# A change to a kernel

A Trainium2 kernel in Tile. Each change is traced through the code before it is run; then its result is given, and at the end why.

## The inputs

From the reference program:

~~~python
kernel_name = 'mk_metaformer_d2_conv_nchw128_e9d46f'
~~~

The reference program's inputs, by name, type and shape:

~~~text
x: float32 [4, 128, 64, 64]
L0_conv_Wq: float32 [128, 128]
L0_conv_bq: float32 [128]
L0_conv_Wk: float32 [128, 128]
L0_conv_bk: float32 [128]
L0_conv_Wv: float32 [128, 128]
L0_conv_bv: float32 [128]
L0_conv_Wo: float32 [128, 128]
L0_conv_bo: float32 [128]
L0_conv_off_dw_w: float32 [32, 1, 7, 7]
L0_conv_off_dw_b: float32 [32]
L0_conv_ln_w: float32 [32]
L0_conv_ln_b: float32 [32]
L0_conv_off_pw_w: float32 [2, 32]
L0_conv_rpe_w: float32 [128, 1, 3, 3]
L0_conv_rpe_b: float32 [128]
L0_ffn_W: float32 [128, 128]
L0_ffn_V: float32 [128, 128]
L0_ffn_gamma: float32 [128]
L0_ffn_beta: float32 [128]
L1_conv_W_in: float32 [8, 128, 512]
L1_conv_conv_w: float32 [8, 256, 4]
L1_conv_conv_b: float32 [8, 256]
L1_conv_W_xproj: float32 [8, 256, 40]
L1_conv_W_dt: float32 [8, 8, 256]
L1_conv_b_dt: float32 [8, 256]
L1_conv_A_log: float32 [8, 256, 16]
L1_conv_D_skip: float32 [8, 256]
L1_conv_W_out: float32 [8, 256, 128]
L1_conv_rms_w: float32 [8, 128]
L1_ffn_gate_w: float32 [64, 128]
L1_ffn_gate_b: float32 [64]
L1_ffn_weight1: float32 [64, 129, 512]
L1_ffn_weight2: float32 [64, 513, 128]
~~~

## The kernel

This version passes the check below. Parts that the changes do not touch are left out, as marked.

~~~python
from contextlib import ExitStack
import concourse.bass as bass
import concourse.tile as tile
from concourse import mybir
from concourse._compat import with_exitstack
from concourse.masks import make_identity
F32 = mybir.dt.float32
AF = mybir.ActivationFunctionType
ALU = mybir.AluOpType
AX = mybir.AxisListType
EXP_LN = "natural_log_exp_and_others"
PSUM = bass.MemoryType.PSUM
DRAM = bass.MemoryType.DRAM
P = 128
B = 4
H = W = 64
L = H * W
G = 4
HD = P // G
K = 7
BLK = 512
ROWS = BLK // W
NBLK = L // BLK
TC = 16
KR, KC = ROWS + K - 1, TC + K - 1
NKEY = KR * KC
CH_ROWS = (5, 5, 4)
CHK = CH_ROWS[0] * KC
NPAD = len(CH_ROWS) * CHK
DEPTH = 8
NH = 2
DI = NH * P
# ... lines 33 to 42 stand in the diff
RT = 128
V_BQ, V_BK, V_BV, V_BO, V_DWB, V_LNW, V_LNB, V_RPEB, V_GAMMA, V_BETA, V_GATEB, V_N = range(12)
class Ops:
    def __init__(self, nc, const):
        self.nc = nc
        self.ident = const.tile([P, P], F32, name="ident")
        make_identity(nc, self.ident)
        self.avg = const.tile([P, P], F32, name="avg")
        nc.vector.memset(self.avg, 1.0 / P)
        self.one = const.tile([P, 1], F32, name="one")
        nc.vector.memset(self.one, 1.0)
        self.eps5 = const.tile([P, 1], F32, name="eps5")
        nc.vector.memset(self.eps5, 1e-5)
        self.eps6 = const.tile([P, 1], F32, name="eps6")
        nc.vector.memset(self.eps6, 1e-6)
    def rstd(self, out, var, eps):
        self.nc.scalar.activation(out, var, AF.Ln, bias=eps)
        self.nc.scalar.activation(out, out, AF.Exp, scale=-0.5)
    def norm(self, out, x, n, avg, eps, work, psum, tag="mm"):
        nc = self.nc
        mean = psum.tile([P, n], F32, tag=tag, name="mean")
        nc.tensor.matmul(mean, avg, x, start=True, stop=True)
        xm = work.tile([P, n], F32, tag="xm", name="xm")
        nc.vector.tensor_tensor(xm, x, mean, ALU.subtract)
        sq = work.tile([P, n], F32, tag="sq", name="sq")
        nc.gpsimd.tensor_tensor(sq, xm, xm, ALU.mult)
        var = psum.tile([P, n], F32, tag=tag, name="var")
        nc.tensor.matmul(var, avg, sq, start=True, stop=True)
        r = work.tile([P, n], F32, tag="rstd", name="rstd")
        self.rstd(r, var, eps)
        shape = list(out.shape)
        if len(shape) == 3:
            xm = xm.rearrange("p (a b) -> p a b", a=shape[1])
            r = r.rearrange("p (a b) -> p a b", a=shape[1])
        nc.gpsimd.tensor_tensor(out, xm, r, ALU.mult)
def rows(ap, a=ROWS):
    return ap.rearrange("p (a b) -> p a b", a=a)
def conv_layer(tc, ops, I, x1_d, wx_d, stats):
    nc = tc.nc
    with ExitStack() as ctx:
        c = ctx.enter_context(tc.tile_pool(name="l0c", bufs=1))
        big = ctx.enter_context(tc.tile_pool(name="l0big", bufs=1))
        w = ctx.enter_context(tc.tile_pool(name="l0w", bufs=2))
        ps = ctx.enter_context(tc.tile_pool(name="l0ps", bufs=3, space=PSUM))
        ps_l = ctx.enter_context(tc.tile_pool(name="l0psl", bufs=2, space=PSUM))
        ps_t = ctx.enter_context(tc.tile_pool(name="l0pst", bufs=2, space=PSUM))
        ps_a = ctx.enter_context(tc.tile_pool(name="l0psa", bufs=1, space=PSUM))
        vec = c.tile([P, V_N], F32, name="vec")
        nc.sync.dma_start(out=vec, in_=I["vec"])
        proj = c.tile([P, 5, P], F32, name="proj")
        nc.sync.dma_start(out=proj, in_=I["proj"])
        wq, wk, wv, wo, wf = (proj[:, i, :] for i in range(5))
        dww = c.tile([P, K * K], F32, name="dww")
        nc.sync.dma_start(out=dww, in_=I["dw"])
        rpe = c.tile([P, 9], F32, name="rpe")
        nc.sync.dma_start(out=rpe, in_=I["rpe"])
        offw = c.tile([P, 2, P], F32, name="offw")
        nc.sync.dma_start(out=offw, in_=I["offw"])
        mask = c.tile([P, 9, NKEY], F32, name="mask")
        nc.sync.dma_start(out=mask, in_=I["mask"])
# ... lines 103 to 109 left out
        for t in range(9):
            nc.vector.tensor_scalar(rwo[:, t, :], wo, rpe[:, t : t + 1], None, ALU.mult)
# ... lines 112 to 115 left out
        scale = HD**-0.5
        for b in range(B):
# ... lines 118 to 120 left out
            qp = big.tile([P, H + 6, W + 6], F32, tag="qp", name="qp", bufs=2)
# ... lines 122 to 128 left out
            for i in range(NBLK):
                r = i * ROWS
                xb = w.tile([P, BLK], F32, tag="xb", name="xb")
                nc.sync.dma_start(out=xb, in_=I["x"][:, b, i * BLK : (i + 1) * BLK])
                ops.norm(xn[:, r : r + ROWS, 0:W], xb, BLK, ops.avg, ops.eps6, w, ps)
                pq = ps.tile([P, BLK], F32, tag="mm", name="pq")
                nc.tensor.matmul(rows(pq), wq, xn[:, r : r + ROWS, 0:W], start=True, stop=True)
                nc.scalar.activation(
                    qp[:, r + 3 : r + 3 + ROWS, 3 : W + 3], rows(pq), AF.Identity, bias=col(V_BQ)
                )
                nc.vector.tensor_scalar(
# ... lines 140 to 143 left out
                    ALU.add,
                )
            for i in range(NBLK):
                r = i * ROWS
                acc = w.tile([P, BLK], F32, tag="acc", name="acc")
                nc.vector.tensor_scalar(
                    rows(acc), qp[:, r : r + ROWS, 0:W], dww[:, 0:1], col(V_DWB), ALU.mult, ALU.add
                )
                for t in range(1, K * K):
                    dy, dx = divmod(t, K)
                    nc.vector.scalar_tensor_tensor(
# ... lines 155 to 158 left out
                        ALU.mult,
                        ALU.add,
                    )
                on = w.tile([P, BLK], F32, tag="on", name="on")
                ops.norm(on, acc, BLK, gavg, ops.eps6, w, ps)
                nc.scalar.activation(on, on, AF.Gelu, bias=col(V_LNB), scale=col(V_LNW))
                frac = []
                for ax in range(2):
                    po = ps.tile([P, BLK], F32, tag="mm", name="po")
                    nc.tensor.matmul(po, offw[:, ax, :], on, start=True, stop=True)
                    f = w.tile([P, BLK], F32, tag=f"frac{ax}", name="f")
                    nc.scalar.activation(f, po, AF.Tanh)
                    nc.gpsimd.tensor_scalar(f, f, 0.5, 0.5, ALU.mult, ALU.add)
# ... lines 172 to 174 left out
                for dy, eng in ((0, nc.gpsimd), (1, nc.vector)):
# ... lines 176 to 178 left out
                    eng.tensor_tensor(rows(t), right, left, ALU.subtract)
                    eng.tensor_tensor(rows(t), rows(t), fx, ALU.mult)
                    eng.tensor_tensor(rows(t), rows(t), left, ALU.add)
# ... lines 182 to 192 left out
            for i in range(NBLK):
# ... lines 194 to 196 left out
                for j in range(W // TC):
# ... lines 198 to 211 left out
                    last = CH_ROWS[2] * KC
# ... lines 213 to 216 left out
                    for g in range(G):
# ... lines 218 to 226 left out
                        lg = w.tile([P, NKEY], F32, tag="lg", name="lg")
                        nc.vector.tensor_tensor(lg, pl, mask[:, m, :], ALU.add)
                        nc.vector.tensor_reduce(
                            top[:, g : g + 1], lg, AX.X, ALU.max, negate=True
                        )
                        nc.gpsimd.tensor_scalar(
                            top[:, g : g + 1], top[:, g : g + 1], scale, None, ALU.mult
# ... lines 234 to 236 left out
                        nc.scalar.activation(
                            ex[:, 0:NKEY],
                            lg,
                            AF.Exp,
                            bias=top[:, g : g + 1],
                            scale=scale,
                            accum_out=tot[:, g : g + 1],
                        )
                        pt = ps_t.tile([P, 3, P], F32, tag="tr", name="pt")
                        for n in range(3):
                            nc.tensor.transpose(
                                pt[:CHK, n, :], ex[:, n * CHK : (n + 1) * CHK], ops.ident
                            )
                        at = w.tile([P, 3, P], F32, tag="at", name="at")
                        nc.scalar.copy(at[:CHK], pt[:CHK])
                        for n, nr in enumerate(CH_ROWS):
                            nc.tensor.matmul(
                                pa[:, ch],
                                at[: nr * KC, n, :],
# ... lines 256 to 261 left out
                    nc.vector.tensor_tensor(
                        att.rearrange("p (g d) -> p g d", g=G),
                        pa.rearrange("p (g d) -> p g d", g=G),
                        tot.unsqueeze(2).to_broadcast([P, G, HD]),
                        ALU.mult,
                    )
                    pt = ps_t.tile([P, 3, P], F32, tag="tr", name="pt")
                    nc.tensor.transpose(pt[:, 0, :], att, ops.ident)
                    nc.vector.tensor_scalar(
                        sblk[:, :, j * TC : (j + 1) * TC],
                        pt[:, 0, :].rearrange("p (a b) -> p a b", a=ROWS),
                        col(V_RPEB),
                        None,
                        ALU.add,
                    )
                po = ps.tile([P, BLK], F32, tag="mm", name="po")
                nc.tensor.matmul(
                    po, wo, sblk.rearrange("p a b -> p (a b)"), start=True, stop=False
                )
                for t in range(9):
                    dy, dx = divmod(t, 3)
                    nc.tensor.matmul(
                        rows(po),
# ... lines 285 to 289 left out
                here = (slice(None), b, slice(i * BLK, (i + 1) * BLK))
                xr = w.tile([P, BLK], F32, tag="xb", name="xr")
                nc.sync.dma_start(out=xr, in_=I["x"][here])
                x1 = w.tile([P, BLK], F32, tag="x1", name="x1")
                nc.vector.scalar_tensor_tensor(x1, po, col(V_BO), xr, ALU.add, ALU.add)
                nc.sync.dma_start(out=x1_d[here], in_=x1)
                tn = w.tile([P, BLK], F32, tag="on", name="tn")
                ops.norm(tn, x1, BLK, ops.avg, ops.eps5, w, ps)
                pw = ps.tile([P, BLK], F32, tag="mm", name="pw")
                nc.tensor.matmul(pw, wf, tn, start=True, stop=True)
                wx = w.tile([P, BLK], F32, tag="wx", name="wx")
                nc.scalar.copy(wx, pw)
                nc.vector.bn_stats(stats[:, b * NBLK + i, :], wx)
                nc.sync.dma_start(out=wx_d[here], in_=wx)
def recurrence(tc, ops, I, stats, wx_d, x1_d, x2_d):
    nc = tc.nc
    with ExitStack() as ctx:
        c = ctx.enter_context(tc.tile_pool(name="rc", bufs=1))
        w = ctx.enter_context(tc.tile_pool(name="rw", bufs=3))
        ps = ctx.enter_context(tc.tile_pool(name="rps", bufs=2, space=PSUM))
        vt = c.tile([P, P], F32, name="vt")
        nc.sync.dma_start(out=vt, in_=I["V"])
        vec = c.tile([P, V_N], F32, name="vec")
        nc.sync.dma_start(out=vec, in_=I["vec"])
        mv = c.tile([P, 2], F32, name="mv")
        nc.vector.bn_aggr(mv, stats.rearrange("p n s -> p (n s)"))
        sc = c.tile([P, 1], F32, name="sc")
        ops.rstd(sc, mv[:, 1:2], ops.eps5)
        nc.vector.tensor_tensor(sc, sc, vec[:, V_GAMMA : V_GAMMA + 1], ALU.mult)
        sh = c.tile([P, 1], F32, name="sh")
        nc.vector.tensor_tensor(sh, mv[:, 0:1], sc, ALU.mult)
        nc.vector.tensor_tensor(sh, vec[:, V_BETA : V_BETA + 1], sh, ALU.subtract)
        y0 = c.tile([P, B], F32, name="y0")
        nc.vector.memset(y0, 0.0)
        before = y0
        for n in range(L // RT):
            here = (slice(None), slice(None), slice(n * RT, (n + 1) * RT))
            wx = w.tile([P, B, RT], F32, tag="wx", name="wx")
            nc.sync.dma_start(out=wx, in_=wx_d[here])
            x1 = w.tile([P, B, RT], F32, tag="x1", name="x1")
            nc.sync.dma_start(out=x1, in_=x1_d[here])
            nc.vector.tensor_scalar(wx, wx, sc, sh, ALU.mult, ALU.add)
            p = ps.tile([P, RT, B], F32, tag="p", name="p")
            nc.tensor.matmul(
                p, ops.ident, wx.rearrange("p b t -> p t b"), start=True, stop=False,
                skip_group_check=True,
            )
            y = w.tile([P, RT, B], F32, tag="y", name="y")
            for t in range(RT):
                nc.tensor.matmul(
                    p[:, t, :], vt, before, start=False, stop=True, skip_group_check=True
                )
                nc.scalar.activation(y[:, t, :], p[:, t, :], AF.Sigmoid)
                before = y[:, t, :]
            nc.gpsimd.tensor_tensor(x1, x1, y.rearrange("p t b -> p b t"), ALU.add)
            nc.sync.dma_start(out=x2_d[here], in_=x1)
W_CONV, W_D, W_MADE = 0, DC * DI, DC * DI + NH * P
W_Z, W_X, W_DT, W_OUT, W_GIVEN = 0, DI, DI + NH * P, 2 * DI + NH * P, 2 * DI + 2 * NH * P
def mamba_weights(tc, ops, I, made_d):
    nc = tc.nc
    with tc.tile_pool(name="mw", bufs=2) as w:
        skip = w.tile([P, DEPTH, NH], F32, name="skip", bufs=1)
        nc.sync.dma_start(out=skip, in_=I["m_skip"])
        for l in range(DEPTH):
            wi = w.tile([P, DI], F32, tag="wi", name="wi")
            nc.sync.dma_start(out=wi, in_=I["m_in"][l])
            taps = w.tile([P, DC, DI], F32, tag="taps", name="taps")
            nc.sync.dma_start(out=taps, in_=I["m_taps"][l].partition_broadcast(P))
            made = w.tile([P, W_MADE], F32, tag="made", name="made")
            for t in range(DC):
                nc.gpsimd.tensor_tensor(
                    made[:, W_CONV + t * DI : W_CONV + (t + 1) * DI], wi, taps[:, t, :], ALU.mult
                )
            for h in range(NH):
                nc.vector.tensor_scalar(
                    made[:, W_D + h * P : W_D + (h + 1) * P],
                    ops.ident,
                    skip[:, l, h : h + 1],
                    None,
# ... lines 369 to 386 stand in the diff
        nc.sync.dma_start(out=bdt, in_=I["m_bdt"])
        rmsw = c.tile([P, DEPTH], F32, name="rmsw")
        nc.sync.dma_start(out=rmsw, in_=I["m_rms"])
        A = c.tile([P, DEPTH, NH, NS], F32, name="A")
# ... lines 391 to 557 stand in the diff
    with ExitStack() as ctx:
        c = ctx.enter_context(tc.tile_pool(name="ec", bufs=1))
        big = ctx.enter_context(tc.tile_pool(name="eb", bufs=1))
        w = ctx.enter_context(tc.tile_pool(name="ew", bufs=2))
        wt = ctx.enter_context(tc.tile_pool(name="ewt", bufs=4))
        ps = ctx.enter_context(tc.tile_pool(name="eps", bufs=4, space=PSUM))
        ps_t = ctx.enter_context(tc.tile_pool(name="epst", bufs=2, space=PSUM))
        gate = c.tile([P, 2, P], F32, name="gate")
        nc.sync.dma_start(out=gate, in_=I["gate"])
        vec = c.tile([P, V_N], F32, name="vec")
        nc.sync.dma_start(out=vec, in_=I["vec"])
        b1 = c.tile([P, NHC, E], F32, name="b1")
        nc.sync.dma_start(out=b1, in_=I["b1"])
        b2 = c.tile([P, E], F32, name="b2")
        nc.sync.dma_start(out=b2, in_=I["b2"])
        pooled = c.tile([P, E, B], F32, name="pooled")
        picks = [big.tile([P, L], F32, name=f"pick{i}") for i in range(B // 2)]
        for pr in range(B // 2):
            lg = big.tile([P, L], F32, tag="lg", name="lg")
            tok = [big.tile([P, NT, P], F32, tag=f"tok{i}", name="tok") for i in range(2)]
            for i in range(NBLK):
                pg = ps.tile([P, BLK], F32, tag="pg", name="pg", bufs=2)
                for k in range(2):
                    x3 = w.tile([P, BLK], F32, tag="x3", name="x3")
                    nc.sync.dma_start(
                        out=x3, in_=x3_d[:, 2 * pr + k, i * BLK : (i + 1) * BLK]
                    )
                    t = w.tile([P, BLK], F32, tag="t", name="t")
                    ops.norm(t, x3, BLK, ops.avg, ops.eps5, w, ps, tag="mm")
                    nc.tensor.matmul(pg, gate[:, k, :], t, start=k == 0, stop=k == 1)
                    pt = ps_t.tile([P, 4, P], F32, tag="pt", name="pt")
                    for n in range(4):
                        nc.tensor.transpose(pt[:, n, :], t[:, n * P : (n + 1) * P], ops.ident)
                    nc.scalar.copy(tok[k][:, 4 * i : 4 * i + 4, :], pt)
                nc.vector.tensor_scalar(
                    lg[:, i * BLK : (i + 1) * BLK], pg, vec[:, V_GATEB : V_GATEB + 1], None, ALU.add
                )
            top = w.tile([P, 8], F32, tag="top", name="top")
            nc.vector.max(out=top, in_=lg)
            neg = w.tile([P, 1], F32, tag="neg", name="neg")
            nc.vector.tensor_scalar(neg, top[:, 0:1], -1.0, None, ALU.mult)
            tot = w.tile([P, 1], F32, tag="tot", name="tot")
            nc.scalar.activation(lg, lg, AF.Exp, bias=neg, accum_out=tot)
            nc.vector.reciprocal(tot, tot)
            nc.vector.tensor_scalar(lg, lg, tot, None, ALU.mult)
            best = w.tile([P, 8], F32, tag="best", name="best")
            nc.vector.max(out=best, in_=lg)
            rest = big.tile([P, L], F32, tag="rest", name="rest")
            nc.vector.match_replace(out=rest, in_to_replace=best, in_values=lg, imm_value=0.0)
            nc.gpsimd.tensor_tensor(picks[pr], lg, rest, ALU.subtract)
            pk = big.tile([P, NT, P], F32, tag="pk", name="pk")
            for q in range(NT // 4):
                pt = ps_t.tile([P, 4, P], F32, tag="pt", name="pt")
                for n in range(4):
                    o = (4 * q + n) * P
                    nc.tensor.transpose(pt[:, n, :], picks[pr][:, o : o + P], ops.ident)
                nc.scalar.copy(pk[:, 4 * q : 4 * q + 4, :], pt)
            for k in range(2):
                pp = ps.tile([P, E], F32, tag="mm", name="pp")
# ... lines 617 to 622 left out
        ohT = c.tile([P, B, E], F32, name="ohT")
        NE = 16
        for q in range(E // NE):
            ph = ps.tile([P, NE, NHC, B], F32, tag="mm", name="ph")
            for n in range(NE):
                e = q * NE + n
                w1 = wt.tile([P, HID], F32, tag="w1", name="w1")
                nc.sync.dma_start(out=w1, in_=I["w1"][e, 0:P, :])
                for k in range(NHC):
                    nc.tensor.matmul(
                        ph[:, n, k, :], w1[:, k * P : (k + 1) * P], pooled[:, e, :],
                        start=True, stop=True,
                    )
            hid = w.tile([P, NE, NHC, B], F32, tag="hid", name="hid")
            for k in range(NHC):
                nc.vector.tensor_tensor(
                    hid[:, :, k, :],
                    ph[:, :, k, :],
                    b1[:, k, q * NE : (q + 1) * NE].unsqueeze(2).to_broadcast([P, NE, B]),
                    ALU.add,
                )
            nc.scalar.activation(hid, hid, AF.Gelu)
            po = ps.tile([P, NE, B], F32, tag="mm", name="po")
            for n in range(NE):
                e = q * NE + n
                w2 = wt.tile([P, NHC, P], F32, tag="w2", name="w2")
                nc.sync.dma_start(
                    out=w2, in_=I["w2"][e, 0:HID, :].rearrange("(k p) o -> p k o", p=P)
                )
                for k in range(NHC):
                    nc.tensor.matmul(
                        po[:, n, :], w2[:, k, :], hid[:, n, k, :],
                        start=k == 0, stop=k == NHC - 1,
                    )
            for b in range(B):
                nc.vector.tensor_tensor(
                    ohT[:, b, q * NE : (q + 1) * NE], po[:, :, b], b2[:, q * NE : (q + 1) * NE],
                    ALU.add,
                )
        for pr in range(B // 2):
            pt = ps_t.tile([P, 4, P], F32, tag="pt", name="pt")
            nc.tensor.transpose(
                pt[:, 0, :], ohT[:, 2 * pr : 2 * pr + 2, :].rearrange("p b e -> p (b e)"), ops.ident
            )
            for k in range(2):
                b = 2 * pr + k
                oh = w.tile([P, P], F32, tag="oh", name="oh")
                nc.vector.memset(oh, 0.0)
                nc.vector.tensor_copy(oh[k * E : (k + 1) * E, :], pt[k * E : (k + 1) * E, 0, :])
                for i in range(NBLK):
                    here = (slice(None), b, slice(i * BLK, (i + 1) * BLK))
                    po = ps.tile([P, BLK], F32, tag="mm", name="po")
                    nc.tensor.matmul(
                        po, oh, picks[pr][:, i * BLK : (i + 1) * BLK], start=True, stop=True
                    )
                    x3 = w.tile([P, BLK], F32, tag="x3", name="x3")
                    nc.sync.dma_start(out=x3, in_=x3_d[here])
                    nc.vector.tensor_tensor(x3, x3, po, ALU.add)
                    nc.sync.dma_start(out=out[here], in_=x3)
@with_exitstack
def tile_kernel(ctx: ExitStack, tc: tile.TileContext, I, out):
    nc = tc.nc
    const = ctx.enter_context(tc.tile_pool(name="const", bufs=1))
    dram = ctx.enter_context(tc.tile_pool(name="scratch", bufs=1, space=DRAM))
    nc.scalar.preload_act_table_set(EXP_LN)
    ops = Ops(nc, const)
    stats = const.tile([P, B * NBLK, 6], F32, name="stats")
    x1_d = dram.tile([P, B, L], F32, name="x1_d")
    x2_d = dram.tile([P, B, L], F32, name="x2_d")
    x3_d = dram.tile([P, B, L], F32, name="x3_d")
    wx_d = dram.tile([P, B, L], F32, name="wx_d")
    made_d = dram.tile([DEPTH, P, W_MADE], F32, name="made_d")
# ... lines 695 to 701 stand in the diff
    def seen(first, count, window, size):
        start = min(max(first - K // 2, 0), size - window)
        q = np.arange(first, first + count)
        k = np.arange(start, start + window)
        lo = np.clip(q - K // 2, 0, size - K)[:, None]
        return (k[None] >= lo) & (k[None] < lo + K)
    r = [seen(f, ROWS, KR, H) for f in (0, ROWS, H - ROWS)]
    c = [seen(f, TC, KC, W) for f in (0, TC, W - TC)]
    m = np.stack([np.einsum("ak,bl->abkl", x, y).reshape(P, NKEY) for x in r for y in c], axis=1)
    return np.where(m, np.float32(0), np.float32(-1e30)).astype(np.float32)
def layouts(a):
    import numpy as np
    def halves(v):
        return np.moveaxis(v.reshape(DEPTH, NH, P, *v.shape[2:]), 2, 0)
    f = {k: np.asarray(v) for k, v in a.items()}
    o = {}
    o["x"] = f["x"].reshape(B, P, L).transpose(1, 0, 2)
    o["proj"] = np.stack(
        [f[n].T for n in ("L0_conv_Wq", "L0_conv_Wk", "L0_conv_Wv", "L0_conv_Wo", "L0_ffn_W")],
        axis=1,
    )
    o["V"] = f["L0_ffn_V"].T
    vec = [f[f"L0_conv_b{n}"] for n in "qkvo"]
    vec += [np.tile(f[f"L0_conv_{n}"], G) for n in ("off_dw_b", "ln_w", "ln_b")]
    vec += [f["L0_conv_rpe_b"], f["L0_ffn_gamma"], f["L0_ffn_beta"], np.tile(f["L1_ffn_gate_b"], 2)]
    o["vec"] = np.stack(vec, axis=1)
    o["dw"] = np.tile(f["L0_conv_off_dw_w"].reshape(HD, K * K), (G, 1))
    o["rpe"] = f["L0_conv_rpe_w"].reshape(P, 9)
    offw = np.zeros((P, 2, P), np.float32)
    for g in range(G):
        ch = slice(g * HD, (g + 1) * HD)
# ... lines 733 to 736 left out
    o["m_in"] = w_in[:, :, :DI]
    o["m_taps"] = f["L1_conv_conv_w"].transpose(0, 2, 1)
    given = np.zeros((DEPTH, P, W_GIVEN), np.float32)
    given[:, :, W_Z : W_Z + DI] = w_in[:, :, DI:]
    for h in range(NH):
        ch = slice(h * P, (h + 1) * P)
        given[:, :, W_X + h * P : W_X + h * P + RK + 2 * NS] = f["L1_conv_W_xproj"][:, ch]
        given[:, :, W_OUT + h * P : W_OUT + (h + 1) * P] = f["L1_conv_W_out"][:, ch]
    given[:, :RK, W_DT : W_DT + DI] = f["L1_conv_W_dt"]
    o["m_given"] = given
# ... lines 747 to 751 left out
    gate = np.zeros((P, 2, P), np.float32)
    gate[:, 0, :E] = f["L1_ffn_gate_w"].T
    gate[:, 1, E:] = f["L1_ffn_gate_w"].T
    o["gate"] = gate
    o["w1"] = f["L1_ffn_weight1"]
# ... lines 757 to 760 left out
def kernel(**inputs):
# ... lines 762 to 764 left out
    arrays, I = {}, {}
    for name, a in layouts(inputs).items():
        arrays[f"in_{name}_dram"] = a
        I[name] = nc.dram_tensor(f"in_{name}_dram", a.shape, F32, kind="ExternalInput").ap()
    out = nc.dram_tensor("out_dram", (P, B, L), F32, kind="ExternalOutput").ap()
    with tile.TileContext(nc) as tc:
        tile_kernel(tc, I, out)
    r = run_bass_kernel_spmd(nc, [arrays], core_ids=[0])
    return r.results[0]["out_dram"].transpose(1, 0, 2).reshape(B, P, H, W)
~~~

## The check

Each version is built for the chip and then run in the instruction-level simulator with its race detector on. The run must end, and the outputs must be finite and agree with the reference within bounds. A version can fail by a data race, a semaphore race, a deadlock, NaN or inf, wrong values, a read of memory that it has not written, or a refusal by the build. The simulator fills memory that was never written with NaN and refuses most reads of bytes that still belong to an earlier tile. Tile gives a tile its slot at its first write; tiles of one tag take their slots in the order in which the code first writes them, while other ready work may be reordered; a deadlock over slots is found when the kernel is built.

## Change 1, to the kernel above

~~~diff
--- before.py
+++ after.py
@@ -33,10 +33,8 @@
 NS = 16
 RK = 8
 DC = 4
-TL = 256
+TL = 512
 NCK = L // TL
-SG = 8
-NSG = NS // SG
 E = 64
 HID = 512
 NHC = HID // P
@@ -369,18 +367,28 @@
                     ALU.mult,
                 )
             nc.sync.dma_start(out=made_d[l], in_=made)
+class Body:
+    def __init__(self, ck, l, b):
+        self.ck, self.l, self.b = ck, l, b
+        self.Cb = {}
 def mamba(tc, ops, I, made_d, x2_d, x3_d):
     nc = tc.nc
+    NSLOT = NS // 2 * NH
+    NB = TL // P
+    HQ = TL // 2
     with ExitStack() as ctx:
         c = ctx.enter_context(tc.tile_pool(name="mc", bufs=1))
         wp = ctx.enter_context(tc.tile_pool(name="mwp", bufs=2))
+        w1 = ctx.enter_context(tc.tile_pool(name="mw1", bufs=1))
         w = ctx.enter_context(tc.tile_pool(name="mwk", bufs=2))
-        bc = ctx.enter_context(tc.tile_pool(name="mbc", bufs=2))
-        sc = ctx.enter_context(tc.tile_pool(name="msc", bufs=3))
-        up = ctx.enter_context(tc.tile_pool(name="mu", bufs=7))
+        dap = ctx.enter_context(tc.tile_pool(name="mda", bufs=4))
+        hsp = ctx.enter_context(tc.tile_pool(name="mhs", bufs=5))
+        cbp = ctx.enter_context(tc.tile_pool(name="mcb", bufs=9))
+        up = ctx.enter_context(tc.tile_pool(name="mu", bufs=6))
         dr = ctx.enter_context(tc.tile_pool(name="mdr", bufs=4, space=DRAM))
-        ps = ctx.enter_context(tc.tile_pool(name="mps", bufs=1, space=PSUM))
-        ps2 = ctx.enter_context(tc.tile_pool(name="mps2", bufs=2, space=PSUM))
+        psf = ctx.enter_context(tc.tile_pool(name="mpf", bufs=2, space=PSUM))
+        psx = ctx.enter_context(tc.tile_pool(name="mpx", bufs=2, space=PSUM))
+        psy = ctx.enter_context(tc.tile_pool(name="mpy", bufs=1, space=PSUM))
         cb = c.tile([P, DEPTH, NH], F32, name="cb")
         nc.sync.dma_start(out=cb, in_=I["m_cb"])
         bdt = c.tile([P, DEPTH, NH], F32, name="bdt")
@@ -391,167 +399,355 @@
         nc.sync.dma_start(out=A, in_=I["m_A"])
         nc.scalar.activation(A, A, AF.Exp)
         nc.vector.tensor_scalar(A, A, -1.0, None, ALU.mult)
+        i64 = c.tile([P, 64], F32, name="i64")
+        nc.vector.tensor_tensor(i64, ops.ident[:, 0:64], ops.ident[:, 64:P], ALU.add)
         tail = c.tile([P, DEPTH, B, DC - 1], F32, name="tail")
         nc.vector.memset(tail, 0.0)
         state = c.tile([P, DEPTH, B, NH, NS], F32, name="state")
         nc.vector.memset(state, 0.0)
-        decays = [c.tile([P, SG, TL + 1], F32, name=f"decay{i}") for i in range(3)]
-        for d in decays:
-            nc.vector.memset(d[:, :, 0:1], 0.0)
-        n_dec = 0
         T0 = DC - 1
         us = {}
         weights = {}
-        def start(ck, b):
-            x2 = w.tile([P, TL], F32, tag="x2", name="x2")
-            nc.sync.dma_start(out=x2, in_=x2_d[:, b, ck * TL : (ck + 1) * TL])
-            us[b] = up.tile([P, T0 + TL], F32, tag="u", name="u")
-            ops.norm(us[b][:, T0:], x2, TL, ops.avg, ops.eps6, w, ps2, tag="o")
+        def bank():
+            return psf.tile([P, TL], F32, tag="f", name="f")
+        def blocks(ap):
+            return ap.rearrange("p (q b t) -> p b q t", q=2, b=NB)
         def load(l):
             made = wp.tile([P, W_MADE], F32, tag="made", name="made")
             nc.sync.dma_start(out=made, in_=made_d[l])
             given = wp.tile([P, W_GIVEN], F32, tag="given", name="given")
             nc.sync.dma_start(out=given, in_=I["m_given"][l])
             weights[l] = made, given
-        def front(l, b):
-            made, given = weights[l]
-            u = us[b]
-            nc.gpsimd.tensor_copy(u[:, 0:T0], tail[:, l, b, :])
-            nc.gpsimd.tensor_copy(tail[:, l, b, :], u[:, TL : TL + T0])
-            px = ps.tile([P, NH, TL], F32, tag="px", name="px")
-            pz = ps.tile([P, NH, TL], F32, tag="pz", name="pz")
-            xc = w.tile([P, NH, TL], F32, tag="xc", name="xc")
+        def start_a(o):
+            o.x2 = w1.tile([P, TL], F32, tag="x2", name="x2")
+            nc.sync.dma_start(out=o.x2, in_=x2_d[:, o.b, o.ck * TL : (o.ck + 1) * TL])
+        def start_b(o):
+            mean = bank()
+            nc.tensor.matmul(mean, ops.avg, o.x2, start=True, stop=True)
+            o.xm = w1.tile([P, TL], F32, tag="xm", name="xm")
+            nc.vector.tensor_tensor(o.xm, o.x2, mean, ALU.subtract)
+        def start_c(o):
+            sq = w1.tile([P, TL], F32, tag="sq", name="sq")
+            nc.scalar.activation(sq, o.xm, AF.Square)
+            o.var = bank()
+            nc.tensor.matmul(o.var, ops.avg, sq, start=True, stop=True)
+            rstd(o.var, ops.eps6)
+        def start_d(o):
+            us[o.b] = up.tile([P, T0 + TL], F32, tag="u", name="u")
+            nc.vector.tensor_tensor(us[o.b][:, T0:], o.xm, o.var, ALU.mult)
+        def rstd(v, eps):
+            r = w1.tile([P, TL], F32, tag="r", name="r")
+            nc.scalar.activation(r, v, AF.Ln, bias=eps)
+            nc.scalar.activation(v, r, AF.Exp, scale=-0.5)
+        def halo(o):
+            o.made, o.given = weights[o.l]
+            o.u = us[o.b]
+            nc.gpsimd.tensor_copy(o.u[:, 0:T0], tail[:, o.l, o.b, :])
+            nc.gpsimd.tensor_copy(tail[:, o.l, o.b, :], o.u[:, TL : TL + T0])
+            o.px = {}
+        def proj(o, h, t):
+            if t == 0:
+                o.px[h] = bank()
+            at = W_CONV + t * DI + h * P
+            nc.tensor.matmul(
+                o.px[h], o.made[:, at : at + P], o.u[:, t : t + TL], start=t == 0, stop=t == DC - 1
+            )
+        def silu(o):
+            o.xc = w.tile([P, NH, TL], F32, tag="xc", name="xc")
+            o.gate = w.tile([P, NH, TL], F32, tag="gate", name="gate")
             for h in range(NH):
-                for t in range(DC):
-                    o = W_CONV + t * DI + h * P
-                    nc.tensor.matmul(
-                        px[:, h, :], made[:, o : o + P], u[:, t : t + TL],
-                        start=t == 0, stop=t == DC - 1,
-                    )
+                nc.scalar.activation(
+                    o.xc[:, h, :], o.px[h], AF.Silu, bias=cb[:, o.l, h : h + 1]
+                )
             for h in range(NH):
-                o = W_Z + h * P
+                pz = bank()
+                at = W_Z + h * P
+                nc.tensor.matmul(pz, o.given[:, at : at + P], o.u[:, T0:], start=True, stop=True)
+                nc.scalar.activation(o.gate[:, h, :], pz, AF.Silu)
+            nc.scalar.preload_act_table_set(EXP_LN)
+        def xproj(o):
+            pd = bank()
+            for h in range(NH):
+                at = W_X + h * P
                 nc.tensor.matmul(
-                    pz[:, h, :], given[:, o : o + P], u[:, T0:], start=True, stop=True
-                )
+                    pd, o.given[:, at : at + P], o.xc[:, h, :], start=h == 0, stop=h == NH - 1
+                )
+            o.dbl = w1.tile([P, NB, 2, 64], F32, tag="dbl", name="dbl")
+            nc.scalar.copy(o.dbl, blocks(pd))
+            o.c_d = dr.tile([NS, TL], F32, tag="c_d", name="c_d")
+            nc.sync.dma_start(
+                out=o.c_d.rearrange("s (q n t) -> s n q t", n=NB, q=2),
+                in_=o.dbl[RK + NS : RK + 2 * NS],
+            )
+        def give_c(o, sp):
+            o.Cb[sp] = cbp.tile([P, 2, TL], F32, tag="Cb", name="Cb")
+            nc.sync.dma_start(
+                out=o.Cb[sp], in_=o.c_d[2 * sp : 2 * sp + 2].partition_broadcast(P)
+            )
+        def step_proj(o):
+            o.pt = {}
             for h in range(NH):
-                nc.scalar.activation(xc[:, h, :], px[:, h, :], AF.Silu, bias=cb[:, l, h : h + 1])
-            gate = w.tile([P, NH, TL], F32, tag="gate", name="gate")
-            silu = nc.scalar.activation(gate, pz, AF.Silu)
-            with tc.issue_after(silu.ins):
-                nc.scalar.preload_act_table_set(EXP_LN)
-            pd = ps.tile([P, TL], F32, tag="pd", name="pd")
+                o.pt[h] = bank()
+                at = W_DT + h * P
+                nc.tensor.matmul(
+                    blocks(o.pt[h]), o.given[:, at : at + P], o.dbl, start=True, stop=True
+                )
+        def softplus(o):
+            o.dt = w.tile([P, NH, TL], F32, tag="dt", name="dt")
+            e = w1.tile([P, NH, TL], F32, tag="yTs", name="e")
+            lg = w1.tile([P, NH, TL], F32, tag="dtx", name="lg")
             for h in range(NH):
-                o = W_X + h * P
-                nc.tensor.matmul(
-                    pd, given[:, o : o + P], xc[:, h, :], start=h == 0, stop=h == NH - 1
-                )
-            dbl = w.tile([P, TL], F32, tag="dbl", name="dbl")
-            nc.vector.tensor_copy(dbl, pd)
-            bc_d = dr.tile([2, NS, TL], F32, tag="bc_d", name="bc_d")
-            nc.sync.dma_start(out=bc_d.rearrange("a s t -> (a s) t"), in_=dbl[RK : RK + 2 * NS, :])
-            Bb = bc.tile([P, NS, TL], F32, tag="Bb", name="Bb")
-            nc.sync.dma_start(out=Bb, in_=bc_d[0].partition_broadcast(P))
-            Cb = bc.tile([P, NS, TL], F32, tag="Cb", name="Cb")
-            nc.sync.dma_start(out=Cb, in_=bc_d[1].partition_broadcast(P))
-            pt = ps.tile([P, NH, TL], F32, tag="pt", name="pt")
-            e = w.tile([P, NH, TL], F32, tag="e", name="e")
-            dt = w.tile([P, NH, TL], F32, tag="dt", name="dt")
-            for h in range(NH):
-                o = W_DT + h * P
-                nc.tensor.matmul(pt[:, h, :], given[:, o : o + P], dbl, start=True, stop=True)
-            for h in range(NH):
-                nc.scalar.activation(e[:, h, :], pt[:, h, :], AF.Abs, bias=bdt[:, l, h : h + 1])
+                nc.scalar.activation(e[:, h, :], o.pt[h], AF.Abs, bias=bdt[:, o.l, h : h + 1])
                 nc.vector.tensor_scalar(
-                    dt[:, h, :], pt[:, h, :], bdt[:, l, h : h + 1], 0.0, ALU.add, ALU.max
+                    o.dt[:, h, :], o.pt[h], bdt[:, o.l, h : h + 1], 0.0, ALU.add, ALU.max
                 )
             nc.scalar.activation(e, e, AF.Exp, scale=-1.0)
-            lg = w.tile([P, NH, TL], F32, tag="lg", name="lg")
             nc.scalar.activation(lg, e, AF.Ln, bias=ops.one)
-            nc.gpsimd.tensor_tensor(dt, dt, lg, ALU.add)
+            nc.gpsimd.tensor_tensor(o.dt, o.dt, lg, ALU.add)
             nc.vector.tensor_scalar(lg, e, 1.0, 1.0, ALU.add, ALU.subtract)
             nc.gpsimd.tensor_tensor(e, e, lg, ALU.subtract)
-            nc.gpsimd.tensor_tensor(dt, dt, e, ALU.add)
-            dtx = w.tile([P, NH, TL], F32, tag="dtx", name="dtx")
-            nc.vector.tensor_tensor(dtx, dt, xc, ALU.mult)
-            return made, given, xc, gate, Bb, Cb, dt, dtx
-        def back(l, b, made, given, xc, gate, Bb, Cb, dt, dtx):
-            nonlocal n_dec
-            y = w.tile([P, NH, TL], F32, tag="y", name="y")
+            nc.gpsimd.tensor_tensor(o.dt, o.dt, e, ALU.add)
+        def step_x(o):
+            o.dtx = w1.tile([P, NH, TL], F32, tag="dtx", name="dtx")
             for h in range(NH):
-                py = ps2.tile([P, TL], F32, tag="py", name="py")
+                to = o.dtx[:, h, :].rearrange("p (n q t) -> p n q t", n=NB, q=2)
+                nc.gpsimd.tensor_tensor(
+                    to, blocks(o.dt[:, h, :]), blocks(o.xc[:, h, :]), ALU.mult
+                )
+        def turn(o, h):
+            if h == 0:
+                o.dtxT = w.tile([P, NH, NB, P], F32, tag="dtxT", name="dtxT")
+            p = bank()
+            for n in range(NB):
+                nc.tensor.transpose(
+                    p[:, n * P : (n + 1) * P],
+                    o.dtx[:, h, n * P : (n + 1) * P],
+                    ops.ident,
+                )
+            nc.scalar.copy(o.dtxT[:, h].rearrange("p n d -> p (n d)"), p)
+        def turn_b(o):
+            o.BT = bank()
+            for n in range(NB):
+                nc.tensor.transpose(
+                    o.BT[:, n * P : (n + 1) * P],
+                    o.dbl[:, n].rearrange("p q t -> p (q t)"),
+                    ops.ident,
+                )
+        def diag(o, n):
+            if n == 0:
+                o.diag = w.tile([P, NB, NS // 2, 64, 2], F32, tag="diag", name="diag")
+            for k in range(2):
+                at = n * P + RK + k
+                nc.vector.tensor_tensor(
+                    o.diag[:, n, :, :, k],
+                    o.BT[:, at : at + NS : 2].unsqueeze(2).to_broadcast([P, NS // 2, 64]),
+                    i64.unsqueeze(1).to_broadcast([P, NS // 2, 64]),
+                    ALU.mult,
+                )
+        def decay(o, j):
+            sp, h = divmod(j, NH)
+            if j == 0:
+                o.dA = {}
+            o.dA[j] = dap.tile([P, 2, TL], F32, tag="dA", name="dA")
+            for k in range(2):
+                s = 2 * sp + k
+                nc.scalar.activation(
+                    o.dA[j][:, k, :], o.dt[:, h, :], AF.Exp, scale=A[:, o.l, h, s : s + 1]
+                )
+        def inputs(o, j):
+            sp, h = divmod(j, NH)
+            if j == 0:
+                o.dBx = {}
+            o.dBx[j] = psx.tile([P, TL, 2], F32, tag="dBx", name="dBx")
+            for n in range(NB):
+                for q in range(2):
+                    at = q * HQ + n * 64
+                    row = slice(q * 64, (q + 1) * 64)
+                    nc.tensor.matmul(
+                        o.dBx[j][:, at : at + 64, :],
+                        o.dtxT[row, h, n, :],
+                        o.diag[row, n, sp],
+                        start=True,
+                        stop=True,
+                    )
+        def scan(o, j):
+            sp, h = divmod(j, NH)
+            if j == 0:
+                o.hs = {}
+            hs = o.hs[j] = hsp.tile([P, 2, TL], F32, tag="hs", name="hs")
+            for k in range(2):
+                s = 2 * sp + k
+                nc.vector.tensor_tensor_scan(
+                    hs[:, k, :],
+                    o.dA[j][:, k, :],
+                    o.dBx[j][:, :, k],
+                    state[:, o.l, o.b, h, s : s + 1],
+                    ALU.mult,
+                    ALU.add,
+                )
+        def times_c(o, j):
+            sp, h = divmod(j, NH)
+            hs = o.hs[j]
+            nc.gpsimd.tensor_copy(
+                state[:, o.l, o.b, h, 2 * sp : 2 * sp + 2].unsqueeze(2), hs[:, :, TL - 1 : TL]
+            )
+            nc.gpsimd.tensor_tensor(hs, hs, o.Cb[sp], ALU.mult)
+        def skips(o):
+            o.yT = psy.tile([P, NH, NB, P], F32, tag="yT", name="yT")
+            for h in range(NH):
+                at = W_D + h * P
+                for n in range(NB):
+                    nc.tensor.matmul(
+                        o.yT[:, h, n, :],
+                        o.xc[:, h, n * P : (n + 1) * P],
+                        o.made[:, at : at + P],
+                        start=n == 0,
+                        stop=True,
+                        skip_group_check=True,
+                    )
+        def add_up(o, j):
+            h = j % NH
+            for k in range(2):
+                for n in range(NB):
+                    nc.tensor.matmul(
+                        o.yT[:, h, n, :],
+                        o.hs[j][:, k, n * P : (n + 1) * P],
+                        ops.ident,
+                        start=False,
+                        stop=True,
+                        is_transpose=True,
+                        skip_group_check=True,
+                    )
+        def leave(o):
+            o.yTs = w1.tile([P, NH, TL], F32, tag="yTs", name="yTs")
+            for h in range(NH):
+                nc.scalar.copy(o.yTs[:, h, :], o.yT[:, h].rearrange("p n d -> p (n d)"))
+            o.y = w1.tile([P, NH, TL], F32, tag="y", name="y")
+        def turn_back(o, h):
+            p = bank()
+            for n in range(NB):
+                nc.tensor.transpose(p[:, n * P : (n + 1) * P], o.yTs[:, h, n * P : (n + 1) * P], ops.ident)
+            nc.vector.tensor_tensor(o.y[:, h, :], p, o.gate[:, h, :], ALU.mult)
+        def out_proj(o):
+            po = bank()
+            for h in range(NH):
+                at = W_OUT + h * P
                 nc.tensor.matmul(
-                    py, made[:, W_D + h * P : W_D + (h + 1) * P], xc[:, h, :],
-                    start=True, stop=False,
-                )
-                for sg in range(NSG):
-                    ss = slice(sg * SG, (sg + 1) * SG)
-                    dA = decays[n_dec % len(decays)]
-                    n_dec += 1
-                    for s in range(SG):
-                        n = sg * SG + s
-                        nc.scalar.activation(
-                            dA[:, s, 1:], dt[:, h, :], AF.Exp, scale=A[:, l, h, n : n + 1]
-                        )
-                    hs = sc.tile([P, SG, TL + 1], F32, tag="hs", name="hs")
-                    nc.vector.tensor_copy(hs[:, :, 0:1], state[:, l, b, h, ss].unsqueeze(2))
-                    nc.vector.tensor_tensor(
-                        hs[:, :, 1:],
-                        dtx[:, h : h + 1, :].to_broadcast([P, SG, TL]),
-                        Bb[:, ss, :],
-                        ALU.mult,
-                    )
-                    flat = hs.rearrange("p s t -> p (s t)")
-                    nc.vector.tensor_tensor_scan(
-                        flat, dA.rearrange("p s t -> p (s t)"), flat, 0.0, ALU.mult, ALU.add
-                    )
-                    nc.vector.tensor_copy(
-                        state[:, l, b, h, ss].unsqueeze(2), hs[:, :, TL : TL + 1]
-                    )
-                    nc.gpsimd.tensor_tensor(hs[:, :, 1:], hs[:, :, 1:], Cb[:, ss, :], ALU.mult)
-                    for s in range(SG):
-                        nc.tensor.matmul(
-                            py, ops.ident, hs[:, s, 1:], start=False,
-                            stop=sg == NSG - 1 and s == SG - 1,
-                        )
-                nc.vector.tensor_tensor(y[:, h, :], py, gate[:, h, :], ALU.mult)
-            po = ps2.tile([P, TL], F32, tag="o", name="po")
-            for h in range(NH):
-                o = W_OUT + h * P
-                nc.tensor.matmul(
-                    po, given[:, o : o + P], y[:, h, :], start=h == 0, stop=h == NH - 1
-                )
-            sq = w.tile([P, TL], F32, tag="sq", name="sq")
-            nc.scalar.activation(sq, po, AF.Square)
-            pm = ps2.tile([P, TL], F32, tag="o", name="pm")
-            nc.tensor.matmul(pm, ops.avg, sq, start=True, stop=True)
-            r = w.tile([P, TL], F32, tag="rstd", name="r")
-            ops.rstd(r, pm, ops.eps5)
-            us[b] = up.tile([P, T0 + TL], F32, tag="u", name="u")
-            nc.vector.scalar_tensor_tensor(
-                us[b][:, T0:], po, rmsw[:, l : l + 1], r, ALU.mult, ALU.mult
-            )
-        def end(ck, b):
-            here = (slice(None), b, slice(ck * TL, (ck + 1) * TL))
-            x3 = w.tile([P, TL], F32, tag="x3", name="x3")
+                    po, o.given[:, at : at + P], o.y[:, h, :], start=h == 0, stop=h == NH - 1
+                )
+            o.sq = w1.tile([P, TL], F32, tag="sq", name="sq")
+            nc.scalar.activation(o.sq, po, AF.Square)
+            o.pos = w1.tile([P, TL], F32, tag="pos", name="pos")
+            nc.scalar.activation(o.pos, po, AF.Copy, scale=rmsw[:, o.l : o.l + 1])
+        def rms(o):
+            o.pm = bank()
+            nc.tensor.matmul(o.pm, ops.avg, o.sq, start=True, stop=True)
+            rstd(o.pm, ops.eps5)
+        def rms_u(o):
+            us[o.b] = up.tile([P, T0 + TL], F32, tag="u", name="u")
+            nc.vector.tensor_tensor(us[o.b][:, T0:], o.pos, o.pm, ALU.mult)
+        def end(o):
+            here = (slice(None), o.b, slice(o.ck * TL, (o.ck + 1) * TL))
+            x3 = w1.tile([P, TL], F32, tag="x3", name="x3")
             nc.sync.dma_start(out=x3, in_=x2_d[here])
-            nc.gpsimd.tensor_tensor(x3, x3, us[b][:, T0:], ALU.add)
+            nc.gpsimd.tensor_tensor(x3, x3, us[o.b][:, T0:], ALU.add)
             nc.sync.dma_start(out=x3_d[here], in_=x3)
-        bodies = [(ck, l, b) for ck in range(NCK) for l in range(DEPTH) for b in range(B)]
-        before = None
-        for body in [*bodies, None]:
-            if body is not None:
-                ck, l, b = body
-                if b == 0:
-                    load(l)
-                if l == 0:
-                    start(ck, b)
-                ahead = front(l, b)
-            if before is not None:
-                (ck, l, b), made = before
-                back(l, b, *made)
-                if l == DEPTH - 1:
-                    end(ck, b)
-            before = body, ahead
+        bodies = [Body(ck, l, b) for ck in range(NCK) for l in range(DEPTH) for b in range(B)]
+        def get(i):
+            return bodies[i] if 0 <= i < len(bodies) else None
+        def front(n, j):
+            if j == 0:
+                halo(n)
+            if j in (0, 1):
+                proj(n, 0, 2 * j)
+                proj(n, 0, 2 * j + 1)
+            elif j in (3, 4):
+                proj(n, 1, 2 * (j - 3))
+                proj(n, 1, 2 * (j - 3) + 1)
+            elif j == 5:
+                silu(n)
+            elif j == 6:
+                xproj(n)
+            elif j == 8:
+                step_proj(n)
+            elif j == 9:
+                softplus(n)
+            elif j == 10:
+                turn_b(n)
+                step_x(n)
+            elif j == 12:
+                turn(n, 0)
+            elif j == 13:
+                turn(n, 1)
+            if 11 <= j <= 12:
+                diag(n, 2 * (j - 11))
+                diag(n, 2 * (j - 11) + 1)
+            if 8 <= j:
+                give_c(n, j - 8)
+        def last(q, j):
+            if j == 1:
+                leave(q)
+            elif j == 2:
+                turn_back(q, 0)
+            elif j == 6:
+                turn_back(q, 1)
+            elif j == 7:
+                out_proj(q)
+            elif j == 10:
+                rms(q)
+            elif j == 11:
+                rms_u(q)
+            elif j == 12 and q.l == DEPTH - 1:
+                end(q)
+        def begin(s, j):
+            if j == 8:
+                start_a(s)
+            elif j == 13:
+                start_b(s)
+            elif j == 14:
+                start_c(s)
+            elif j == 15:
+                start_d(s)
+        load(0)
+        for s in bodies[0:2]:
+            for j in range(NSLOT):
+                begin(s, j)
+        for j in range(NSLOT):
+            front(bodies[0], j)
+        decay(bodies[0], 0)
+        decay(bodies[0], 1)
+        inputs(bodies[0], 0)
+        for i in range(len(bodies) + 1):
+            o, n, q, s = get(i), get(i + 1), get(i - 1), get(i + 2)
+            if o is not None and o.b == 1 and i + 3 < len(bodies):
+                load((o.l + 1) % DEPTH)
+            for j in range(NSLOT):
+                if o is not None:
+                    if j + 2 < NSLOT:
+                        decay(o, j + 2)
+                    elif n is not None:
+                        decay(n, j + 2 - NSLOT)
+                    if j + 1 < NSLOT:
+                        inputs(o, j + 1)
+                    elif n is not None:
+                        inputs(n, 0)
+                    scan(o, j)
+                    times_c(o, j)
+                    if j == 2:
+                        skips(o)
+                    elif j == 3:
+                        add_up(o, 0)
+                        add_up(o, 1)
+                    elif j > 3:
+                        add_up(o, j - 2)
+                if q is not None and j < 2:
+                    add_up(q, NSLOT - 2 + j)
+                if q is not None:
+                    last(q, j)
+                if n is not None:
+                    front(n, j)
+                if s is not None and s.l == 0:
+                    begin(s, j)
 def experts(tc, ops, I, x3_d, out):
     nc = tc.nc
     NT = L // P
@@ -695,7 +891,8 @@
     mamba_weights(tc, ops, I, made_d)
     conv_layer(tc, ops, I, x1_d, wx_d, stats)
     recurrence(tc, ops, I, stats, wx_d, x1_d, x2_d)
-    mamba(tc, ops, I, made_d, x2_d, x3_d)
+    with tc.manual_schedule():
+        mamba(tc, ops, I, made_d, x2_d, x3_d)
     experts(tc, ops, I, x3_d, out)
 def attention_masks():
     import numpy as np
~~~

### Trace

1. Hunks in order.
 - Constants: TL 256→512, so NCK = 8; SG and NSG go.
 - Body class: holds the per-body tiles.
 - Pools: w1 (1 buf), w (2), dap 4, hsp 5, cbp 9, up 6, dr 4; PSUM pools psf 2, psx 2, psy 1.
 - Setup: i64 is added, the decay tiles go.
 - `front`/`back` become small steps over 16 slots: start_*, halo, proj, silu, xproj, give_c, step_proj, softplus, step_x, turn, turn_b, diag, decay, inputs, scan, times_c, skips, add_up, leave, turn_back, out_proj, rms, rms_u, end.
 - Driver: bodies i+2, i+1, i and i-1 are interleaved, with `load` at b == 1.
 - Call site: `with tc.manual_schedule()` around mamba.

2. PSUM space. `f` is [P,512] fp32, one bank, times 2 = 2. `dBx` is [P,512,2], two banks, times 2 = 4. `yT` is [P,2,4,128], two banks, times 1 = 2. The sum is 8 of 8 banks, so it fits.

3. SBUF bytes per partition. w1: seven tags of 2048 plus three of 4096 = 26624. w: (4·4096 + 16384)·2 = 65536. mwp: (5120 + 4096)·2 = 18432. dA 16384, hs 20480, Cb 36864, u about 12480. mc about 5920, const about 1888. The total is about 204608 against about 208 KiB. It fits with about 8 KiB left.

4. `inputs` layout. `blocks` reads time as q·256 + n·64 + t. dtxT row (q t) of block n holds that time. `diag` multiplies BT column n·128 + 8 + k + 2sp by `i64`, which is 1 where p % 64 = t'. The K = 64 product puts dtx·B at column q·256 + n·64 + t', the right place. Do row tiles 0 and 64 meet in one bank? `at = q * HQ + n * 64` with a factor 2 puts q=0 at fp32 columns 0..511 and q=1 at 512..1023. Those are separate banks, so the row-tile rule of the Trainium skill's PSUM page is kept.

5. Operand legality. `scan` has dA in SBUF and dBx in PSUM, one PSUM tensor. rms_u, start_d, turn_back and diag also have one each. The gpsimd instructions touch only SBUF tiles (u, tail, dt, xc, hs, Cb, state, x3). Nothing is illegal there.

6. yT flags. `start=n==0` clears each h bank once, and later n find clear bits and overwrite. `add_up` then uses start=False with `is_transpose=True` on fp32. The Trainium skill's PSUM page denies accumulation only to 1- and 2-byte transposes. It does not state outright that fp32 transposes add, so a small doubt stays. yT has one buffer: add_up(q,15) and `leave(q)` come at j=1, `skips(o)` at j=2. Lifetimes do not overlap.

7. Small rings, in live tiles.
 - dA: j, j+1, j+2, so 3 of 4.
 - dBx: j and j+1, so 2 of 2; dBx[j-1] is read by scan(j-1) first.
 - hs: at j=3 tiles 0..3, so 4 of 5.
 - Cb: at j=14, 1 of o and 7 of n, so 8 of 9.
 - diag: o's is used to j=14 and n's starts at j=11, so 2 of 2. dtxT is the same from j=12.
 - dt: n's starts at j=9, o's is read until decay(15) at j=13, and q's is finished. 2 of 2.
 - xc: n's starts at j=5, and o's last read is skips at j=2.

8. w1 shared tags. yTs: leave(q) at j=1, read at 2 and 6, then `e` at 9. dtx: `lg` at 9, dtx at 10, turns at 12 and 13. sq: out_proj 7, rms 10, start_c 14. All are disjoint.

9. Weights. load(l+1) runs at o=(l,1). The last use of layer l-1 is out_proj of body i-2, in iteration i-1. Two buffers suffice.

10. Ring `f`, two banks, taken from the free pool. px[0] at j=0, turn_back p at 2 (freed), px[1] at 3. At j=5 silu reads both px and then takes pz0 and pz1. Then come p and pd at 6, po at 7, pt[0] and pt[1] at 8, freed at 9. pm and BT at 10; pm is freed at 11, turn p at 12 and again at 13, BT freed at 12. mean at 13, var at 14..15. By itself this ring never needs a third bank.

11. Ring `gate`: `w` has bufs=2 and `o.gate = w.tile([P, NH, TL], F32, tag="gate", name="gate")`. The first write is in silu(n) at j=5: `nc.scalar.activation(o.gate[:, h, :], pz, AF.Silu)`. The reads are in `nc.vector.tensor_tensor(o.y[:, h, :], p, o.gate[:, h, :], ALU.mult)`, called from last(q,j) with h=0 at j=2 and h=1 at j=6. Can n's tile start while q's still has a read to come?
 - Prologue: front(bodies[0]) writes gate0 into the first slot.
 - i=0, j=5: n=body 1 writes gate1 into the second slot. q is None, so nothing is released.
 - i=1, j=2: turn_back(body 0, 0) reads gate0 half 0.
 - i=1, j=5: silu(body 2) writes gate2. gate1 waits for i=2. gate0 still has half 1 to be read.
 - i=1, j=6: turn_back(body 0, 1) is gate0's last read, and it is later in the code.
 Three gates are live at j=5 with two slots.

12. Could reordering save it by moving turn_back(body 0, 1) ahead? It takes a tile of tag `f` through `p = bank()`. Tiles of one tag are first written in code order, so pz0 and pz1 come before p. pz0 and pz1 hold both banks. pz0 is freed only by the gate2 activation, which waits for gate0. gate0 is freed only by the multiply that reads p, and p waits for a bank. The cycle closes whatever the order of other work. `manual_schedule` in any case offers no sign of hoisting the read.

13. Remaining places. u: body k's tile lives from iteration k-3 (j=11) to k-1 (j=5), at most about 4 of 6. start_d for body i+2 follows end of body i-2 by an iteration, so `us[b]` is not mixed up. State is copied after both scans and reused only a chunk later.

14. Weighing. Layout, PSUM and SBUF totals and the other rings hold. The fp32 transpose accumulation is only a doubt, met at run time. The gate ring is certain at the first steady iteration (i=1, j=5) on every schedule, and a slot cycle is found at build. The forecast is a deadlock.

Verdict before the run: it deadlocks (chance of passing: 4 in 100).

### Result

The version deadlocked.

~~~text
DeadlockException: Deadlock detected!
Tile gate_24851 (needed by I-24856, InstActivation from kernel.py::466) is waiting for a slot of tag 'gate' (without tag= or offset=, a tile's tag is its name) of pool 'mwk' (bufs=2); all of that tag's slots are held by gate_24069, gate_24320.
Tile f_24886 (needed by I-24887, InstMatmult from kernel.py::629) is waiting for a slot of tag 'f' (without tag= or offset=, a tile's tag is its name) of pool 'mpf' (bufs=2); all of that tag's slots are held by f_24854, f_24857.
If the tiles on a line above must be live at the same time, raise bufs= for their tag or give some of them another tag.
  line 967, in kernel: with tile.TileContext(nc) as tc:
~~~

## Trying a fix

Steps 11 and 12 found this fault. gate_24851, wanted by I-24856, is gate2; gate_24069 and gate_24320 are gate0 and gate1. f_24886 is turn_back's p, and f_24854 and f_24857 hold both banks. Reading gate0's second half at j=2 frees its slot before silu at j=5.

~~~diff
--- before.py
+++ after.py
@@ -690,5 +690,4 @@
             elif j == 2:
                 turn_back(q, 0)
-            elif j == 6:
                 turn_back(q, 1)
             elif j == 7:
~~~

Both reads of the old gate now precede silu, so two slots suffice. At j=2 only px[0] holds an f bank; the two p tiles use the other in turn, each freed by its multiply, before px[1] at j=3. Both halves of yTs are written at j=1, and y waits until j=7. No memory is added. The recounted rings and totals fit; the accumulating fp32 transposes and the space estimate are the remaining risks. Chance of passing: 85 in 100.

The patched version was refused by the build.

~~~text
ValueError: Unable to balance aps with more than 3 dims for APs c_d_24084 and dbl_24082 with shapes [16, 4, 2, 64] and [16, 8, 1, 64]; aps [[512, 16], [64, 4], [256, 2], [1, 64]] and [[512, 16], [64, 8], [1, 1], [1, 64]]
  Generated at kernel.py:478
  line 966, in kernel: with tile.TileContext(nc) as tc:
~~~

### A second try, on top of the first

The run no longer reports the deadlock: the gate fault is gone, and a build refusal that it hid now shows. The first patch touched no DMA. The message names c_d_24084 and dbl_24082, written and read by the dma_start in xproj. With TL = 512 and NB = 4, the destination view "s n q t" is [16, 4, 2, 64] with steps 512, 64, 256, 1. Going from n to q and from q to t, no pair of neighbouring dims merges, so it has four dims. The source is contiguous over its 512 elements per row, but the destination alone exceeds the limit of three. The change set this off by reordering time in one transfer. A repair that leaves give_c and times_c as they are must keep c_d in time order, since give_c hands it to times_c. One DMA per q does so: steps 512, 128, 1 at the source and 512, 64, 1 at the destination.

~~~diff
--- before.py
+++ after.py
@@ -476,8 +476,9 @@
             nc.scalar.copy(o.dbl, blocks(pd))
             o.c_d = dr.tile([NS, TL], F32, tag="c_d", name="c_d")
-            nc.sync.dma_start(
-                out=o.c_d.rearrange("s (q n t) -> s n q t", n=NB, q=2),
-                in_=o.dbl[RK + NS : RK + 2 * NS],
-            )
+            for q in range(2):
+                nc.sync.dma_start(
+                    out=o.c_d[:, q * HQ : (q + 1) * HQ].rearrange("s (n t) -> s n t", n=NB),
+                    in_=o.dbl[RK + NS : RK + 2 * NS, :, q, :],
+                )
         def give_c(o, sp):
             o.Cb[sp] = cbp.tile([P, 2, TL], F32, tag="Cb", name="Cb")
~~~

Each DMA now has three dims of sizes 16, 4 and 64 on both sides, and the two write disjoint halves of c_d before give_c reads it. Tile tracks both writes, so no race is expected. The other printed DMAs of mamba have plain or broadcast rows. No tile or slot is added. Another late build rule, and values from the accumulating fp32 transposes, which have not been run yet, remain the risk. Chance of passing: 83 in 100.

The patched version passed the check.

The run confirms that both reads of q's gate fit before `silu(n)`, and that one `c_d` store per q stays within the DMA limit. The patched version was not run on a chip. The patch cures both faults and adds no memory. It gives up the spacing between the two `turn_back` calls, which now take the one free `f` bank in turn at j=2, and it issues one more DMA per body.

## Why change 1 failed

Two rules decide the case. By the check's text, tiles of one tag are first written in code order, so no other work could be moved ahead to break the cycle. Before the change, `front` of the next body ran ahead of `back` of the last, with no third body between, so two gates were live on two slots. The change put a body between them and left the last read of the old gate one slot behind the new gate's first write.

The second rule comes from the build's own refusal: a DMA's two access patterns must balance within three dims. Before the change, `bc_d` was stored in the order in which `dbl` held it, so its rows were plain. After it, `blocks` puts n outside q in `dbl`, while time in `c_d` runs with q outside n, so the store reordered time inside a row.

On a chip. The build stops while the instructions are being ordered, so no program exists and nothing reaches a chip.

The trace in hindsight. The forecast was right, and for the right cause: steps 11 and 12 hold. Recounted, the totals of steps 2 and 3 hold, as do the ring counts of steps 8 and 10. Step 7 stops at j=14 for Cb; at j=15 eight of n are live, with o's last already read. Step 13's "at most about 4 of 6" is a loose bound; the code order gives about two live. Step 5's Pool list leaves out `lg`, `e` and `dtx`, all in SBUF. The trace checked engine operands but not the dims of the DMAs, so it passed over the `c_d` store, which the build refused once the cycle was gone. Step 6's doubt about accumulating fp32 transposes is settled for the simulator only, since the patched version keeps those lines and passes. No step needed left-out lines.

To carry over. When bodies are interleaved over slots, count each ring from first write to last read across all bodies in flight. Where a ring is one short, check whether the releasing read itself needs a slot of another ring that the blocked instruction is holding. For any DMA whose views are strided or rearranged, count the dims that do not merge on each side.
